# A change to a kernel

A Trainium2 kernel in raw Bass. Each change is traced through the code before it is run; then its result is given, and at the end why.

## The inputs

From the reference program:

~~~python
kernel_name = 'mk_gnn_ffn_d2_gnn_r32_ca5d2a'
~~~

The reference program's inputs, by name, type and shape:

~~~text
x: float32 [3125, 256]
src: int32 [50000]
dst: int32 [50000]
edge_weight: float32 [50000]
L0_gnn_weight: float32 [256, 256]
L0_ffn_router_w: float32 [8, 256]
L0_ffn_w1: float32 [8, 682, 256]
L0_ffn_w2: float32 [8, 256, 682]
L0_ffn_w3: float32 [8, 682, 256]
L1_gnn_W: float32 [256, 256]
L1_gnn_b: float32 [256]
L1_ffn_gamma: float32 [256]
L1_ffn_beta: float32 [256]
L1_ffn_Wr: float32 [256, 8]
L1_ffn_br: float32 [8]
L1_ffn_W1: float32 [8, 256, 512]
L1_ffn_b1: float32 [8, 512]
L1_ffn_W2: float32 [8, 512, 256]
L1_ffn_b2: float32 [8, 256]
~~~

## The kernel

This version passes the check below. Parts that the changes do not touch are left out, as marked.

~~~python
import concourse.bass as bass
from concourse import mybir
from contextlib import ExitStack
FP32 = mybir.dt.float32
FP16 = mybir.dt.float16
BF16 = mybir.dt.bfloat16
I32 = mybir.dt.int32
ALU = mybir.AluOpType
ACT = mybir.ActivationFunctionType
AX = mybir.AxisListType
P = 128
NODES, C = 3125, 256
EDGES = 50000
NT = 26
# ... lines 15 to 18 left out
EC = 392
ELAST = EDGES - (P - 1) * EC
PADKEY = NT * P
NCH = 416
# ... lines 23 to 29 stand in the diff
DU = 14
E8 = 8
H0 = 682
H0C = 6
H0R = H0 - 5 * P
H1 = 512
TT = 56
TP = 4
FT = NT // TP
TR = NT - FT * TP
FIRST = 3
PRE = 4
GP = (EC // (TT // 2) - 2) // 2
EPS = 1e-5
BIG = 3.0e38
HALF = H0 // 2
CLAMPED = "table() limits the offsets to those of the last tile or expert before they are stored"
class Chain:
    def __init__(self, eng, sem):
        self.eng, self.sem, self.n, self.i, self.per, self.start = eng, sem, 0, None, 0, 0
    def __call__(self, ins, wait=True):
        ins.then_inc(self.sem, 1)
        self.n += 1
        if wait:
# ... lines 54 to 60 left out
    def loop(self, count, per, body, lo=0):
        if lo == 0:
            body(0)
            lo = 1
        entry = self.n
        with self.eng.Fori(lo, count) as i:
            self.n, self.i, self.per, self.start = 0, i, per, entry - lo * per
            body(i)
            assert self.n == per, (self.n, per)
            self.i, self.n = None, entry + (count - lo) * per
def after(eng, sem, value):
    if isinstance(value, int) and value <= 0:
        return
    eng.wait_ge(sem, value)
def turns(eng, count, body, peel=1):
    for i in range(peel):
        body(i)
    with eng.Fori(peel, count) as i:
        body(i)
def gnn_moe_program(nc, x_in, src, dst, edge_weight, w_gnn0, router0, w1_0, w2_0, w3_0,
                    w_gnn1, b_gnn1, gamma, beta, wr1, br1, w1_1, b1_1, w2_1, b2_1, out):
    ctx = ExitStack()
    with ctx:
        def sb(name, shape, dt=FP32):
            return ctx.enter_context(nc.sbuf_tensor(name, shape, dt))
        def sem(name):
            return ctx.enter_context(nc.semaphore(name))
# ... lines 88 to 96 left out
        tables = [support_t, u1_t, u2_t]
        X = sb("X", [P, NT * C])
        A = sb("A", [P, NT * C])
        W = sb("W", [P, 34112])
        S = sb("S", [P, 6 * C])
# ... lines 102 to 113 left out
        dinv2 = sb("dinv2", [P, NT])
        mv = sb("mv", [P, NT, 2])
        rstd = sb("rstd", [P, NT])
        stats = S[:, 0:NT // 2 * 6].rearrange("p (t n) -> p t n", n=6)
        small = sb("small", [P, 192])
        istage = sb("istage", [P, 32], I32)
        pstage = sb("pstage", [P, 2, 14])
        x3 = X[:, :].rearrange("p (t c) -> p t c", c=C)
        a3 = A[:, :].rearrange("p (t c) -> p t c", c=C)
        ps = ctx.enter_context(nc.psum_tensor("ps", [P, 8, 512], FP32))
# ... lines 124 to 130 stand in the diff
        key_i, oth_i, t1_i, t2_i = [earr(k).bitcast(I32) for k in range(11, 15)]
        w_f = earr(15)
        assert 16 * EC <= NT * C
        words0 = X[:, 11 * EC:11 * EC + 3 * CP].rearrange("p (t w) -> p t w", w=3)
# ... lines 135 to 141 left out
        ta1, tb1, pos1 = [S[:, k * EC:(k + 1) * EC] for k in range(3)]
        behind1 = S[0:NB, 0:NCH]
# ... lines 144 to 218 left out
        v_signal = small[0:1, 190:191]
        cnt = small[:, 0:26]
# ... lines 221 to 229 left out
        act_step = sem("act_step")
# ... lines 231 to 261 left out
        hop_table = [sem(f"hop{h}_table") for h in range(3)]
        hop_start = [sem(f"hop{h}_start") for h in range(3)]
# ... lines 264 to 268 left out
        proj = [{n: sem(f"proj{k}_{n}") for n in ("xn", "tr", "xt", "mm", "ev")} for k in range(4)]
        support_out = [sem(f"support_out{s}") for s in range(2)]
        routed = sem("routed")
        wgT_ready = sem("wgT_ready")
        dve_to_act = sem("dve_to_act")
        act_to_dve = sem("act_to_dve")
        ffn = [{n: sem(f"ffn{m}_{n}") for n in ("tx", "fT", "h", "act", "hh", "th", "hT", "y", "ys", "bias")} for m in range(2)]
        xs_loaded = [[sem(f"xs{m}_loaded{s}") for s in range(2)] for m in range(2)]
        ys_stored = [[sem(f"ys{m}_stored{s}") for s in range(2)] for m in range(2)]
        y_gathered = [[sem(f"y{m}_gathered{s}") for s in range(TP)] for m in range(2)]
        comb_used = [sem(f"comb{m}_used") for m in range(2)]
        out_done = sem("out_done")
        block = ctx.enter_context(nc.Block())
        NI = NT // 2
        def tile(ap3, t):
            if isinstance(t, int):
                return ap3[:, t, :]
            return ap3[:, bass.ds(t, 1), :].rearrange("p a c -> p (a c)")
        def col(ap2, t):
            return ap2[:, bass.ds(t, 1)] if not isinstance(t, int) else ap2[:, t:t + 1]
        def stores_of(h):
            return 16 * (FT + (1 if h < TR // 2 else 0))
        ON_DVE, ON_PE = (mybir.EngineType.DVE,), (mybir.EngineType.PE,)
        def in_registers(engine, row, lo, n, most):
            part = row[0:1, lo:lo + n] if isinstance(lo, int) else row[0:1, bass.ds(lo, n)]
            _, regs = nc.values_load_multi_w_load_instructions(part, engines=engine, min_val=0, max_val=most,
# ... lines 295 to 300 left out
        def _(sp):
            sp.dma_start(x3[:, 0:NI, :], x_in[0:NI * P, :].rearrange("(t p) c -> p t c", p=P)).then_inc(x_half_loaded[0], 16)
            sp.dma_start(x3[:, NI:FULL, :], x_in[NI * P:FULL * P, :].rearrange("(t p) c -> p t c", p=P)).then_inc(x_half_loaded[1], 16)
# ... lines 304 to 314 left out
                def turn(i, halves=2):
                    for h in range(halves):
                        q = TP * i + 2 * h
                        sp.wait_ge(ready, q + 2)
                        sp.nop(nofuse=True)
                        sp.dma_start(rows[:, q:q + 2, :] if isinstance(q, int) else rows[:, bass.ds(q, 2), :],
                                     from_slots[:, 2 * h:2 * h + 2, :]).then_inc(done[h], 16)
                turns(sp, FT, turn)
                turn(FT, TR // 2)
            store_tiles(support_t, ot, proj[0]["ev"], support_out)
            for h in range(2):
                sp.wait_ge(placed[0][h], 64 * (CP // 8))
            sp.wait_ge(sort_mm, EC - CP)
# ... lines 328 to 340 left out
            def mixture(m):
                yr = y_t[m].rearrange("(t p) c -> t p c", p=P)
                def store(q, s):
                    sp.wait_ge(ffn[m]["ys"], q + 1)
                    sp.nop(nofuse=True)
                    row = yr[q, :, :] if isinstance(q, int) else yr[bass.ds(q, 1), :, :].rearrange("t p c -> (t p) c")
                    sp.dma_start(row, ys[:, s, :]).then_inc(ys_stored[m][s], 16)
                with sp.Fori(0, TT // 2) as i:
                    for s in range(2):
                        store(2 * i + s, s)
            store_tiles(xn_t, xn[1], proj[1]["xn"], xn_stored[0])
# ... lines 352 to 355 left out
            sp.wait_ge(ffn[0]["y"], TT)
            sp.dma_start(wgn, w_gnn1.rearrange("(m p) c -> p m c", p=P)).then_inc(gnn1_loaded, 16)
            sp.dma_start(bg, b_gnn1.rearrange("(a n) -> a n", a=1).to_broadcast([P, C])).then_inc(gnn1_loaded, 16)
            for k in range(2):
                sp.dma_start(gamT[:, k:k + 1], gamma[k * P:(k + 1) * P].rearrange("(p a) -> p a", a=1)).then_inc(gnn1_loaded, 16)
                sp.dma_start(betT[:, k:k + 1], beta[k * P:(k + 1) * P].rearrange("(p a) -> p a", a=1)).then_inc(gnn1_loaded, 16)
# ... lines 362 to 369 stand in the diff
                    for e in range(E8):
                        sp.wait_ge(hops_mm[1], (e + 1) * (NCH // (E8 + 2)))
                        sp.dma_start(W1v[:, e], w1_1[e].rearrange("(k p) n -> p k n", p=P)).then_inc(ffn1_loaded, 16)
                        sp.dma_start(W2v[:, e], w2_1[e].rearrange("(k p) n -> p k n", p=P)).then_inc(ffn1_loaded, 16)
                    sp.dma_start(b1b, b1_1.rearrange("(a e) n -> a (e n)", a=1).to_broadcast([P, E8 * H1])).then_inc(ffn1_loaded, 16)
                    sp.dma_start(b2b, b2_1.rearrange("(a e) n -> a (e n)", a=1).to_broadcast([P, E8 * C])).then_inc(ffn1_loaded, 16)
            store_tiles(xn_t, xn[3], proj[3]["xn"], xn_stored[1])
# ... lines 377 to 382 left out
            for s in range(2):
                sp.wait_ge(support_out[s], stores_of(s))
                for m in range(2):
# ... lines 386 to 392 stand in the diff
            pool.iota(iota_h[:, :], [[1, NCH]], base=0, channel_multiplier=0, allow_small_or_imprecise_dtypes=True).then_inc(pool_step, 1)
            pool.iota(pcol[:, :], [[0, 1]], base=0, channel_multiplier=1, allow_small_or_imprecise_dtypes=True).then_inc(pool_step, 1)
            pch = Chain(pool, pool_step)
            pch.n = 3
            def stage(*pairs):
                for dst_ap, src_ap in pairs:
                    pch(pool.tensor_copy(dst_ap, src_ap), wait=False)
                pch.sync()
                pool.nop(nofuse=True)
            def at(ap, lo, n):
                return ap[:, lo:lo + n] if isinstance(lo, int) else ap[:, bass.ds(lo, n)]
            def hop(h):
                edges = idx_s[0 if h == 0 else 1]
                rows = hop_rows[h]
                def turn(i):
                    for half in range(2):
                        g0 = i * GU + 8 * half
                        after(pool, hops_mm[h], g0 - 8)
                        st = istage[:, 8 * half:8 * half + 8]
                        stage((st, at(edges, g0, 8)))
                        for g in range(8):
                            pool.indirect_dma_start(rows[:, 8 * half + g, :], None, tables[h],
                                                    bass.IndirectOffsetOnAxis(ap=st[:, g:g + 1], axis=0)
                                                    ).then_inc(row_gathered[8 * half + g], 16)
                pch.loop(HT, 2, turn)
            def place(k, places, words, count, n):
                def turn(i):
                    for half in range(2):
                        place_group(k, places, words, i * 2 * n + n * half, half, n, i * (16 * n))
                pch.loop(count, 4, turn)
            def place_group(k, places, words, c0, half, n, done_before):
# ... lines 424 to 428 left out
                for g in range(n):
                    pool.indirect_dma_start(sorted_t[k], bass.IndirectOffsetOnAxis(ap=st[:, g:g + 1], axis=0),
                                            pst[:, g, :], None).then_inc(placed[k][half], 16)
# ... lines 432 to 435 left out
                def turn(i):
                    st = istage[:, 16:18]
                    for s in range(2):
                        after(pool, xs_loaded[m][s], i * 16)
                    stage((st, at(token_of, 2 * i, 2)))
                    for s in range(2):
                        if not (isinstance(i, int) and i == 0):
                            pool.wait_ge(ffn[m]["tx"], 2 * i + (s - 1))
                            pool.nop(nofuse=True)
                        pool.indirect_dma_start(xs[:, s, :], None, xn_t,
                                                bass.IndirectOffsetOnAxis(ap=st[:, s:s + 1], axis=0)
                                                ).then_inc(xs_loaded[m][s], 16)
                        if m == 0:
                            place_group(1, place1A, words1A, i * 2 * GP + (PRE * 2 * (GP + 1) + GP * s), s, GP,
                                        i * (16 * GP) + 16 * PRE * (GP + 1))
                pch.loop(TT // 2, 5 if m == 0 else 1, turn)
            def mixture_gather(m):
                for s in range(2):
                    pool.wait_ge(ys_stored[m][s], 16 * TT // 2)
                def turn(i, halves=2):
                    for h in range(halves):
                        t = TP * i + 2 * h
                        after(pool, comb_used[m], t - 2)
                        st = istage[:, 20 + 4 * h:24 + 4 * h].rearrange("p (k s) -> p k s", k=2)
                        stage((st, gath_i[:, :, t:t + 2] if isinstance(t, int) else gath_i[:, :, bass.ds(t, 2)]))
                        for s in range(2):
                            for k in range(2):
                                pool.indirect_dma_start(yg[:, 2 * h + s, k, :], None, y_t[m],
                                                        bass.IndirectOffsetOnAxis(ap=st[:, k, s:s + 1], axis=0)
                                                        ).then_inc(y_gathered[m][2 * h + s], 16)
                pch.loop(FT, 2, turn)
                turn(FT, TR // 2)
# ... lines 468 to 473 left out
            place(0, t2_i, words0, CP // 8, 4)
            for s in range(2):
                pool.wait_ge(support_out[s], stores_of(s))
            pool.wait_ge(sort_ready[0], 1)
            pool.wait_ge(hop_start[0], 1)
            hop(0)
            pool.wait_ge(kept_loaded, 16)
            place(1, place1A, words1A, PRE, GP + 1)
# ... lines 482 to 490 stand in the diff
        @block.tensor
        def _(pe):
            def project(k, rhs, n):
                sm = proj[k]
                def product(q, s):
                    pe.wait_ge(sm["xt"], q + 1)
                    after(pe, sm["ev"], q - (TP - 1))
                    for b in range(2):
                        last = nc.tensor.matmul(ps[:, TP + s, 0:n], xT[k][:, s, b * P:(b + 1) * P], rhs[:, b, :],
                                                start=(b == 0), stop=(b == 1))
                    last.then_inc(sm["mm"], 1)
                def turn(i, tiles=TP):
                    for s in range(tiles):
                        q = TP * i + s
                        pe.wait_ge(sm["xn"], q + 1)
                        after(pe, sm["xt"], q - (TP - 1))
                        for b in range(2):
                            last = nc.tensor.transpose(ps[:, s, b * P:(b + 1) * P], xn[k][:, s, b * P:(b + 1) * P], ident[:, :])
                        last.then_inc(sm["tr"], 1)
                    if not (isinstance(i, int) and i == 0):
                        for s in range(TP):
                            product(TP * (i - 1) + s, s)
                turns(pe, FT, turn, peel=2)
                turn(FT, TR)
                for s in range(TR):
                    product(TP * FT + s, s)
            def prefix(k, n):
                pe.wait_ge(small_mm_in, k)
                nc.tensor.matmul(ps[:, 7, 0:n], below[:, :], cnt[:, 0:n], start=True, stop=True)
                nc.tensor.matmul(ps[:, 7, 32:32 + n], ones[:, :], cnt[:, 0:n], start=True, stop=True).then_inc(small_mm_out, 1)
# ... lines 521 to 523 left out
            def invert(m):
                for k in range(2):
                    pe.wait_ge(token_onehots, 2 * m + k + 1)
                    for t in range(NB):
                        last = nc.tensor.matmul(ps[:, 6, 0:TT], inv_lane[:, t, :], inv_tile[:, t, :],
                                                start=(k == 0 and t == 0), stop=(k == 1 and t == NB - 1), skip_group_check=True)
                    last.then_inc(token_mm, 1)
            def prep(e):
                for w in range(2):
                    pe.wait_ge(raw_loaded[w], e * 32 + 32)
                    for b in range(2):
                        after(pe, raw_copied, e * 12 + 2 * b + (2 if w else -6))
                        for j in range(H0C):
                            n = P if j < 5 else H0R
                            last = nc.tensor.transpose(ps[:, 2 * b + j // 4, (j % 4) * P:(j % 4) * P + n],
                                                       raw13[0:n, w, j, b * P:(b + 1) * P], ident[0:n, 0:n])
                            if j == 3 or j == 5:
                                last.then_inc(raw_transposed, 1)
                pe.wait_ge(raw_loaded[2], e * 16 + 16)
                after(pe, raw_copied, e * 12)
                for j in range(H0C):
                    n = P if j < 5 else H0R
                    for mb in range(2):
                        last = nc.tensor.transpose(ps[0:n, 4 + j // 2, j % 2 * C + mb * P:j % 2 * C + (mb + 1) * P],
                                                   raw2[:, mb, j * P:j * P + n], ident[:, :])
                    if j % 2:
                        last.then_inc(raw_transposed, 1)
# ... lines 551 to 555 left out
            pe.wait_ge(proj[0]["ev"], NT)
            for b in range(2):
                last = nc.tensor.transpose(ps[:, 4, b * E8:(b + 1) * E8], rwn[:, b * P:(b + 1) * P], ident[0:E8, 0:E8])
            last.then_inc(small_mm_out, 1)
            pe.wait_ge(act_step, 1)
# ... lines 561 to 566 left out
            def sort_columns(i):
                for s in range(SU):
# ... lines 569 to 572 left out
                    for j in range(5):
                        piece = Lh[:, s, j, :] if j < 2 else Lb[:, s, j - 1, :]
                        last = nc.tensor.matmul(ps[:, j, 0:NCH], piece, oc[:, s, :],
                                                start=start, stop=not start, skip_group_check=True)
                    last.then_inc(sort_mm, 1)
            def hop(h):
                rows, oh = hop_rows[h], hop_oh[h]
                def turn(i):
                    for g in range(GU):
                        q = GU * i + g
                        pe.wait_ge(row_gathered[g], i * 16 + (16 * HT * h + 16))
                        pe.wait_ge(hops_oh[h], q + 1)
                        after(pe, hops_added[h], q - 3)
                        nc.tensor.matmul(ps[:, g % 4, 0:C], oh[:, g % 4, :], rows[:, g, :],
                                         start=True, stop=True).then_inc(hops_mm[h], 1)
# ... lines 588 to 596 left out
            def mixture(m):
# ... lines 598 to 601 left out
                def turn_x(q, s, i):
                    pe.wait_ge(xs_loaded[m][s], i * 16 + 16)
                    for b in range(2):
                        last = nc.tensor.transpose(ps[:, 6, b * P:(b + 1) * P], xs[:, s, b * P:(b + 1) * P], ident[:, :])
                    last.then_inc(sm["tx"], 1)
                def turn_h(q):
                    pe.wait_ge(sm["hh"], q + 1)
                    for j in range(nj):
                        n = rows_of(j)
                        last = nc.tensor.transpose(ps[0:n, 4 + j // 4, (j % 4) * P:(j % 4 + 1) * P], hh[:, j * P:j * P + n], ident[:, :])
                    last.then_inc(sm["th"], 1)
                def up(q, e):
                    pe.wait_ge(sm["fT"], q + 1)
                    if m == 0:
                        for part in range(4):
                            for b in range(2):
                                at = b * 2 * H0 + part * HALF
                                last = nc.tensor.matmul(ps[:, part, 0:HALF], fT[:, b * P:(b + 1) * P],
                                                        W13[:, bass.ds(e * W13N + at, HALF)], start=(b == 0), stop=(b == 1))
                        last.then_inc(sm["h"], 1)
                    else:
                        for b in range(2):
                            last = nc.tensor.matmul(ps[:, 0, :], fT[:, b * P:(b + 1) * P],
                                                    W1b[:, bass.ds(e * (2 * H1) + b * H1, H1)], start=(b == 0), stop=(b == 1))
                        last.then_inc(sm["h"], 1)
                def down(q, e, count=None):
                    pe.wait_ge(sm["hT"], q + 1)
                    after(pe, sm["ys"], q)
# ... lines 630 to 635 left out
                    for j in range(nj):
                        n = rows_of(j)
                        last = nc.tensor.matmul(ps[:, 7, 0:C], hT[0:n, j * P:(j + 1) * P],
                                                w[0:n, bass.ds(e * n_w + j * C, C)], start=(j == 0), stop=(j == nj - 1))
# ... lines 640 to 655 stand in the diff
            turns(pe, (EC - CP) // SU, sort_columns)
            hop(0)
            pe.wait_ge(act_step, 1)
            project(1, rwT, E8)
# ... lines 660 to 664 left out
            for b in range(2):
                for mb in range(2):
                    last = nc.tensor.transpose(ps[:, b, mb * P:(mb + 1) * P], wgn[:, mb, b * P:(b + 1) * P], ident[:, :])
            last.then_inc(small_mm_out, 1)
# ... lines 669 to 671 left out
            project(2, wgT, C)
            project(3, wr_s, E8)
            prefix(6, E8)
            invert(1)
            pe.wait_ge(routed, 2)
            pe.wait_ge(ffn1_loaded, 16 * (2 * E8 + 2))
            mixture(1)
# ... lines 679 to 690 stand in the diff
                        act.wait_ge(sm["tr"], q + 1)
                        after(act, sm["mm"], q - (TP - 1))
                        if k == 3:
# ... lines 694 to 707 stand in the diff
                              scale=gamT[:, b:b + 1], bias=betT[:, b:b + 1])
                return last
            def root(k):
                act.wait_ge(dve_to_act, k)
                AF(rstd[:, :], rstd[:, :], ACT.Sqrt).then_inc(act_to_dve, 1)
            def load_raw(part, e):
                if part < 2:
                    t = (w1_0, w3_0)[part]
                    tv = t[e, :, :] if isinstance(e, int) else t[bass.ds(e, 1), :, :].rearrange("a h c -> (a h) c")
                    act.dma_start(raw13[:, part, 0:5, :], tv[0:5 * P, :].rearrange("(j p) c -> p j c", p=P)).then_inc(raw_loaded[part], 16)
                    act.dma_start(raw13[0:H0R, part, 5, :], tv[5 * P:H0, :]).then_inc(raw_loaded[part], 16)
                else:
                    tv = w2_0[e, :, :] if isinstance(e, int) else w2_0[bass.ds(e, 1), :, :].rearrange("a c h -> (a c) h")
                    act.dma_start(raw2, tv.rearrange("(m p) h -> p m h", p=P)).then_inc(raw_loaded[2], 16)
            def prep(e, last=False):
                def next_raw(part):
# ... lines 724 to 727 left out
                for w in range(2):
                    for b in range(2):
                        for half in range(2):
                            n += 1
                            width = 512 if half == 0 else H0 - 512
                            at = b * 2 * H0 + w * H0 + half * 512
# ... lines 734 to 736 left out
                            AF(W13[:, bass.ds(e * W13N + at, width)] if not isinstance(e, int) else W13[:, e * W13N + at:e * W13N + at + width],
                               ps[:, 2 * b + half, 0:width], ACT.Copy).then_inc(raw_copied, 1)
                for j0, j1, r, bank, at in ((0, 2, P, 4, 0), (2, 4, P, 5, 0), (4, 5, P, 6, 0), (5, 6, H0R, 6, C)):
# ... lines 740 to 744 left out
                    AF(W2[0:r, bass.ds(e * W2N + j0 * C, width)] if not isinstance(e, int) else W2[0:r, e * W2N + j0 * C:e * W2N + j0 * C + width],
                       ps[0:r, bank, at:at + width], ACT.Copy).then_inc(raw_copied, 1)
            for part in range(3):
# ... lines 748 to 754 stand in the diff
                prep(e)
            with act.Fori(FIRST, E8 - 1) as e:
                prep(e)
            prep(E8 - 1, last=True)
            def weigh(i):
                for s in range(SU):
                    q = SU * i + s
                    act.wait_ge(sort_onehot_plain, q + 1)
                    after(act, sort_mm, q - SU + 1)
                    for j, part in enumerate((wh_f, wm_f, wl_f)):
                        last = AF(Lb[:, s, 1 + j, :], Lb[:, s, 0, :], ACT.Copy, scale=col(part, q + CP))
                    last.then_inc(sort_weighted, 1)
            turns(act, (EC - CP) // SU, weigh)
            def mixture(m):
                sm = ffn[m]
                def transposed_x(q):
                    act.wait_ge(sm["tx"], q + 1)
                    if m == 1:
                        scale_shift(fT, ps[:, 6, 0:C]).then_inc(sm["fT"], 1)
                    else:
                        AF(fT, ps[:, 6, 0:C], ACT.Copy).then_inc(sm["fT"], 1)
                def transposed_h(q):
                    act.wait_ge(sm["th"], q + 1)
                    if m == 0:
                        AF(hT[:, 0:512], ps[:, 4, :], ACT.Copy)
                        AF(hT[:, 512:640], ps[:, 5, 0:P], ACT.Copy)
                        AF(hT[0:H0R, 640:768], ps[0:H0R, 5, P:2 * P], ACT.Copy).then_inc(sm["hT"], 1)
                    else:
                        AF(hT[:, 0:512], ps[:, 4, :], ACT.Copy).then_inc(sm["hT"], 1)
                def nonlinear(q):
                    if m == 0:
                        act.wait_ge(sm["h"], q + 1)
                        for part in range(2):
                            AF(sil[:, part * HALF:(part + 1) * HALF], ps[:, part, 0:HALF], ACT.Silu).then_inc(sm["act"], 1)
# ... lines 789 to 805 stand in the diff
            act.wait_ge(small_mm_out, 7)
            AF(wgT[:, 0, :], ps[:, 0, 0:C], ACT.Copy)
            AF(wgT[:, 1, :], ps[:, 1, 0:C], ACT.Copy).then_inc(wgT_ready, 1)
# ... lines 809 to 826 stand in the diff
        @block.vector
        def _(dve):
            V = nc.vector
            ch = Chain(dve, dve_step)
            loop = ch.loop
            MID_TURN = -(-NI // TP)
            def half_stats(half):
                for t in range(NI):
                    ch(V.bn_stats(stats[:, t, :], x3[:, NI * half + t, :]), wait=False)
                ch.sync()
                for t in range(NI):
                    ch(V.bn_aggr(mv[:, NI * half + t, :], stats[:, t, :]), wait=False)
                ch.sync()
            def inverse_root(k):
                V.tensor_scalar(rstd[:, :], mv[:, :, 1], EPS, None, ALU.add).then_inc(dve_to_act, 1)
                dve.wait_ge(act_to_dve, k)
                ch(V.reciprocal(rstd[:, :], rstd[:, :]))
            def layernorm_stats(k, loaded=None, first=0):
                for half in range(first, 2):
                    if loaded:
                        dve.wait_ge(loaded[half], 16 + 16 * half)
                    half_stats(half)
                inverse_root(k)
            def normalise(t, out_ap, scale):
                return V.tensor_scalar(out_ap, tile(x3, t), mv_mean(t), col(scale, t), ALU.subtract, ALU.mult)
            def mv_mean(t):
                return mv[:, bass.ds(t, 1), 0:1].rearrange("p a b -> p (a b)") if not isinstance(t, int) else mv[:, t, 0:1]
            ch(V.memset(small[:, :], 0.0), wait=False)
# ... lines 855 to 861 left out
            def give(i, tiles=TP):
                for s in range(tiles):
                    q = TP * i + s
                    after(dve, proj[0]["tr"], q - (TP - 1))
                    normalise(q, xn[0][:, s, :], rstd).then_inc(proj[0]["xn"], 1)
# ... lines 867 to 875 left out
            def offsets_begin(below_t):
                ch(V.tensor_tensor(padn[0:NB, 0:NB], incl[0:NB, 0:NB], ident[0:NB, 0:NB], ALU.mult))
                ch(V.tensor_reduce(small[0:NB, 188:189], padn[0:NB, 0:NB], AX.X, ALU.add))
                V.tensor_scalar(below_t, iota_h[0:NB, 0:NCH], float(P), small[0:NB, 188:189], ALU.mult, ALU.is_ge).then_inc(small_mm_in, 1)
# ... lines 880 to 884 left out
            def split_key(key, low_out, tile_out, low_i, tile_i):
                ch(V.tensor_scalar(tile_i, key, 7, None, ALU.arith_shift_right), wait=False)
                ch(V.tensor_scalar(low_i, key, P - 1, None, ALU.bitwise_and))
                ch(V.tensor_copy(tile_out, tile_i), wait=False)
# ... lines 889 to 894 left out
            def offsets(k, row):
                ch(V.memset(goff[k][:, 0:2], 0), wait=False)
                ch(V.tensor_scalar(goff[k][:, 2:NCH + 2], ps[row:row + 1, 7, 64:64 + NCH], float(NB - 1), float(C), ALU.min, ALU.mult))
            dve.wait_ge(proj[0]["xn"], NT)
# ... lines 899 to 903 left out
            ch(V.tensor_scalar(oth_f, oth_i, -float(MID), None, ALU.add), wait=False)
            for b in range(NB):
                ch(V.tensor_scalar((t1_f, t2_f, pos_f, lane_f)[b % 4], key_f, float(b), None, ALU.is_equal, ALU.add,
                                   accum_out=cnt[:, b:b + 1]), wait=(b % 4 == 3))
# ... lines 908 to 915 left out
            for n, part in enumerate((low_f, oth_f, w_f)):
                ch(V.tensor_copy(words0[:, :, n], part[:, 0:CP]), wait=False)
# ... lines 918 to 923 left out
            ch(V.tensor_scalar(t2_i, t1_i, P - 1, None, ALU.bitwise_and), wait=False)
# ... lines 925 to 950 left out
            V.memset(A[:, :], 0.0).then_inc(hop_start[0], 1)
            dve.wait_ge(hop_start[0], 1)
            def hop(h):
                e = 0 if h == 0 else 1
                oh = hop_oh[h]
                def onehot(q, g):
                    after(dve, hops_mm[h], q - 3)
                    if h == 0:
                        ins = V.tensor_scalar(oh[:, g % 4, :], iota_f[:, :], col(low_s[e], q), col(wgt_s, q), ALU.is_equal, ALU.mult)
                    else:
                        ins = V.tensor_scalar(oh[:, g % 4, :], iota_f[:, :], col(low_s[e], q), None, ALU.is_equal)
                    ins.then_inc(hops_oh[h], 1)
# ... lines 963 to 969 left out
                def turn(i, beside=()):
                    for g in range(GU):
                        q = GU * i + g
                        if g % 8 == 0:
                            offs = offsets_of(q)
                        onehot(q, g)
                        if not (isinstance(i, int) and i == 0 and g < 2):
                            add(q - 2, (g - 2) % GU, offs[g % 8])
                        if g in beside:
                            beside[g](i)
# ... lines 980 to 996 left out
            def second_words(i):
                dve.wait_ge(edges_loaded[1], 64)
                ch(V.tensor_copy(words1[:, :, 1], ta1.bitcast(I32)), wait=False)
                split_key(place1, words1[:, :, 0], key1, tb1.bitcast(I32), pos1.bitcast(I32))
            def second_count(n):
                def count(i):
                    b = 5 * i - 5 + n
                    ch(V.tensor_scalar(tb1, key1, iota_f[:, bass.ds(b, 1)], None, ALU.is_equal, ALU.add,
                                       accum_out=cnt[:, bass.ds(b, 1)]))
# ... lines 1006 to 1018 left out
            def second_places(i):
# ... lines 1020 to 1025 left out
                ch(V.scalar_tensor_tensor(tb1, key1, float(NT), ta1, ALU.is_equal, ALU.mult))
# ... lines 1027 to 1035 left out
            def route_project(k):
                m = 0 if k == 1 else 1
                def turn(i, tiles=TP):
                    for s in range(tiles):
                        q = TP * i + s
                        after(dve, proj[k]["tr"], q - (TP - 1))
# ... lines 1042 to 1049 stand in the diff
                    got = ps[:, TP:TP + n, 0:E8]
                    if k == 1:
                        V.tensor_copy(dstt, got).then_inc(proj[k]["ev"], n)
# ... lines 1053 to 1060 stand in the diff
                return v.rearrange("p (t a) -> p t a", a=1).to_broadcast([P, NT, E8])
            def masks(val, drop):
                ch(V.tensor_copy(wrev, iota_f[:, 0:E8]))
                ch(V.tensor_scalar(wrev, wrev, -1.0, float(E8), ALU.mult, ALU.add))
                wb = wrev.rearrange("p (a e) -> p a e", a=1).to_broadcast([P, NT, E8])
                for k in range(2):
                    ch(V.tensor_reduce(v1 if k == 0 else v2, val, AX.X, ALU.max))
                    ch(V.tensor_tensor(ta, val, bc(v1 if k == 0 else v2), ALU.is_equal))
                    ch(V.tensor_tensor(ta, ta, wb, ALU.mult))
# ... lines 1070 to 1072 left out
                    if k == 0:
                        ch(V.tensor_scalar(ta, Mk, -drop, None, ALU.mult))
# ... lines 1075 to 1080 left out
            def places(m):
                V.tensor_reduce(cnt[:, 0:E8], MS, AX.X, ALU.add).then_inc(small_mm_in, 1)
# ... lines 1083 to 1089 left out
                ch(V.tensor_scalar(gath_i[:, :, :].rearrange("p k t -> p (k t)"), fpos, -1.0, 0.0, ALU.add, ALU.max), wait=False)
# ... lines 1091 to 1099 left out
                for k in range(2):
# ... lines 1101 to 1104 left out
                    ch(V.tensor_tensor(inv_tile, iota_h[:, 0:TT].rearrange("p (a n) -> p a n", a=1).to_broadcast([P, NB, TT]),
                                       spread(tiles, TT), ALU.is_equal), wait=False)
                    ch(V.tensor_tensor(inv_lane, iota_h[:, 0:P].rearrange("p (a n) -> p a n", a=1).to_broadcast([P, NB, P]),
                                       spread(lanes, P), ALU.is_equal))
                    V.tensor_tensor(inv_tile, inv_tile, spread(v1b[:, 0:NB], TT), ALU.mult).then_inc(token_onehots, 1)
# ... lines 1110 to 1114 left out
                V.tensor_scalar(token_of[:, :], ps[:, 6, 0:TT], float(MID), None, ALU.add).then_inc(token_ready, 1)
            def combine(m):
                def turn(i, tiles=TP):
                    for s in range(tiles):
                        t = TP * i + s
                        dve.wait_ge(y_gathered[m][s], i * 32 + 32)
                        ch(V.scalar_tensor_tensor(tile(x3, t), yg[:, s, 0, :], col(gate[:, 0, :], t), tile(x3, t), ALU.mult, ALU.add))
                        V.scalar_tensor_tensor(tile(x3, t), yg[:, s, 1, :], col(gate[:, 1, :], t), tile(x3, t), ALU.mult, ALU.add).then_inc(comb_used[m], 1)
# ... lines 1123 to 1134 left out
            V.tensor_tensor(tb, lg, bc(v1), ALU.subtract).then_inc(dve_to_act, 1)
            dve.wait_ge(act_to_dve, 3)
# ... lines 1137 to 1146 left out
            def mixture(m):
                sm = ffn[m]
                def some(arr, lo, n):
                    part = arr[:, lo:lo + DU] if isinstance(lo, int) else arr[:, bass.ds(lo, DU)]
                    return part.rearrange("p (t a) -> p t a", a=1).to_broadcast([P, DU, n])
                def hidden(q):
                    if m == 0:
                        for part in range(2):
                            dve.wait_ge(sm["act"], q * 2 + (part + 1))
                            ins = V.tensor_tensor(hh[:, part * HALF:(part + 1) * HALF], sil[:, part * HALF:(part + 1) * HALF],
                                                  ps[:, 2 + part, 0:HALF], ALU.mult)
                        ins.then_inc(sm["hh"], 1)
                    else:
                        e = in_registers(ON_DVE, eoff, q, 1, E8 - 1)[0]
                        dve.wait_ge(sm["h"], q + 1)
                        V.tensor_tensor(sil[:, 0:H1], ps[:, 0, :], b1b[:, bass.ds(e * H1, H1)], ALU.add).then_inc(sm["bias"], 1)
# ... lines 1163 to 1173 left out
                def turn(i):
                    if m == 0:
                        after(dve, sm["y"], 2 * i - 1)
                        V.tensor_tensor(low_oh, iota_h[:, 1:P + 1].rearrange("p (a n) -> p a n", a=1).to_broadcast([P, DU, P]),
                                        some(words1A[:, :, 0], i * DU, P), ALU.is_equal)
                        V.tensor_tensor(tile_oh, iota_h[:, 0:NT].rearrange("p (a n) -> p a n", a=1).to_broadcast([P, DU, NT]),
                                        some(key1A, i * DU, NT), ALU.is_equal).then_inc(counted_onehot, 1)
                    for s in range(2):
                        q = 2 * i + s
                        hidden(q)
                        if s == 1:
                            result(q - 1, 0, i)
                        elif not (isinstance(i, int) and i == 0):
                            result(q - 1, 1, i - 1)
                turns(dve, TT // 2, turn, peel=2)
                result(TT - 1, 1, TT // 2 - 1)
            ch(V.memset(dinv2[:, :], 1.0))
# ... lines 1191 to 1193 left out
            ch(V.tensor_scalar(low_s[1][:, :], back1[:, :, 0], -1.0, None, ALU.add), wait=False)
            V.tensor_copy(idx_s[1][:, :], back1[:, :, 1]).then_inc(sort_ready[1], 1)
            ch(V.reciprocal(dinv2[:, :], dinv2[:, :]))
# ... lines 1197 to 1233 stand in the diff
            def add_logits(i):
                for s in range(2):
                    t = 2 * i + s
                    ch(V.scalar_tensor_tensor(tile(x3, t), tile(a3, t), col(rstd, t), tile(x3, t), ALU.add, ALU.add), wait=False)
            loop(NI, 2, add_logits)
            ch.sync()
            layernorm_stats(6)
            route_project(3)
            masks(lg, BIG)
            V.tensor_tensor(v3, v2, v1, ALU.subtract).then_inc(dve_to_act, 1)
            dve.wait_ge(act_to_dve, 7)
            ch(V.tensor_scalar(v1, v3, 1.0, None, ALU.add))
            ch(V.reciprocal(gate[:, 0, :], v1))
            ch(V.tensor_tensor(gate[:, 1, :], v3, gate[:, 0, :], ALU.mult))
            places(1)
            mixture(1)
            combine(1)
# ... lines 1251 to 1273 left out
~~~

## The check

Each version is built for the chip and then run in the instruction-level simulator with its race detector on. The run must end, and the outputs must be finite and agree with the reference within bounds. A version can fail by a data race, a semaphore race, a deadlock, NaN or inf, wrong values, a read of memory that it has not written, or a refusal by the build. The simulator fills memory that was never written with NaN and refuses most reads of bytes that still belong to an earlier tile.

## Change 1, to the kernel above

~~~diff
--- before.py
+++ after.py
@@ -23,7 +23,7 @@
 RANK_AT = 6
 GU = 16
 HT = NCH // GU
-CP = 168
+CP = 176
 SLOTS = P * NCH
 MID = 1600
 SU = 4
@@ -124,7 +124,7 @@
         def slots(area, at):
             return area[:, at:at + TP * C].rearrange("p (s c) -> p s c", s=TP)
         ot = slots(S, 0)
-        exp_out = S[:, 0:2 * C].rearrange("p (s c) -> p s c", s=2)
+        exp_out = slots(S, 0)
         def earr(k):
             return X[:, k * EC:(k + 1) * EC]
         key_f, low_f, oth_f, wh_f, wm_f, wl_f, lane_f, chunk_f, pos_f, t1_f, t2_f = [earr(k) for k in range(11)]
@@ -362,8 +362,10 @@
             sp.dma_start(wr_s, wr1.rearrange("(k p) e -> p k e", p=P)).then_inc(gnn1_loaded, 16)
             sp.dma_start(br_s, br1.rearrange("(a n) -> a n", a=1).to_broadcast([P, E8])).then_inc(gnn1_loaded, 16)
             for h in (1, 2):
-                sp.wait_ge(hop_start[h], 1)
-                sp.dma_start(tables[h].rearrange("(t p) c -> p t c", p=P), a3).then_inc(hop_table[h], 16)
+                for half in range(2):
+                    sp.wait_ge(hop_start[h], half + 1)
+                    sp.dma_start(tables[h].rearrange("(t p) c -> p t c", p=P)[:, half * NI:(half + 1) * NI, :],
+                                 a3[:, half * NI:(half + 1) * NI, :]).then_inc(hop_table[h], 16)
                 if h == 1:
                     W1v = W1b.rearrange("p (e k n) -> p e k n", e=E8, k=2)
                     W2v = W2b.rearrange("p (e k n) -> p e k n", e=E8, k=4)
@@ -386,7 +388,7 @@
                     sp.wait_ge(ys_stored[m][s], 16 * TT // 2)
                     sp.wait_ge(xn_stored[m][s], stores_of(s))
             for h in (1, 2):
-                sp.wait_ge(hop_table[h], 16)
+                sp.wait_ge(hop_table[h], 32)
         @block.gpsimd
         def _(pool):
             pool.iota(iota_f[:, :], [[1, P]], base=0, channel_multiplier=0, allow_small_or_imprecise_dtypes=True).then_inc(pool_step, 1)
@@ -482,9 +484,9 @@
             mixture_rows(0)
             mixture_gather(0)
             pool.wait_ge(sort_ready[1], 1)
-            pool.wait_ge(hop_table[1], 16)
+            pool.wait_ge(hop_table[1], 32)
             hop(1)
-            pool.wait_ge(hop_table[2], 16)
+            pool.wait_ge(hop_table[2], 32)
             hop(2)
             mixture_rows(1)
             mixture_gather(1)
@@ -640,16 +642,20 @@
                     last.then_inc(sm["y"], 1)
                 def expert(q):
                     return in_registers(ON_PE, eoff, q, 1, E8 - 1)[0]
-                def turn(i):
+                def turn(i, last=False):
                     for s in range(2):
                         q = 2 * i + s
-                        turn_x(q, s, i)
-                        if not (isinstance(i, int) and s == 0):
+                        first = isinstance(i, int) and i == 0 and s == 0
+                        if not first:
                             turn_h(q - 1)
                         up(q, expert(q))
-                        if not (isinstance(i, int) and s == 0):
+                        if not (last and s == 1):
+                            turn_x(q + 1, 1 - s, i + s)
+                        if not first:
                             down(q - 1, expert(q - 1), i if m == 0 and s == 1 else None)
-                turns(pe, TT // 2, turn)
+                turn_x(0, 0, 0)
+                turns(pe, TT // 2 - 1, turn)
+                turn(TT // 2 - 1, last=True)
                 turn_h(TT - 1)
                 down(TT - 1, expert(TT - 1))
             pe.wait_ge(raw_copied, 12 * E8)
@@ -679,12 +685,17 @@
         @block.scalar
         def _(act):
             AF = nc.scalar.activation
-            def project(k, evacuate):
+            def evacuation(q, s, n):
+                act.wait_ge(proj[0]["mm"], q + 1)
+                after(act, support_out[s // 2], n * 16)
+                AF(ot[:, s, :], ps[:, TP + s, 0:C], ACT.Copy).then_inc(proj[0]["ev"], 1)
+            def exps(q, s, n):
+                act.wait_ge(proj[2]["ev"], q + 1)
+                after(act, act_step, q - (TP - 2))
+                AF(exp_out[:, s, :], tile(a3, q), ACT.Exp, bias=col(rstd, q), accum_out=col(dinv2, q)).then_inc(act_step, 1)
+            def project(k, evacuate=None):
+                late = 2 if k == 2 else 1
                 sm = proj[k]
-                def evacuation(q, s, n):
-                    act.wait_ge(sm["mm"], q + 1)
-                    after(act, support_out[s // 2], n * 16)
-                    AF(ot[:, s, :], ps[:, TP + s, 0:C], ACT.Copy).then_inc(sm["ev"], 1)
                 def turn(i, tiles=TP):
                     for s in range(tiles):
                         q = TP * i + s
@@ -694,14 +705,15 @@
                             scale_shift(xT[k][:, s, :], ps[:, s, 0:C]).then_inc(sm["xt"], 1)
                         else:
                             AF(xT[k][:, s, :], ps[:, s, 0:C], ACT.Copy).then_inc(sm["xt"], 1)
-                    if evacuate and not (isinstance(i, int) and i == 0):
+                    if evacuate and not (isinstance(i, int) and i < late):
                         for s in range(TP):
-                            evacuation(TP * (i - 1) + s, s, i - 1)
-                turns(act, FT, turn, peel=2)
+                            evacuate(TP * (i - late) + s, s, i - late)
+                turns(act, FT, turn, peel=3)
                 turn(FT, TR)
                 if evacuate:
-                    for s in range(TR):
-                        evacuation(TP * FT + s, s, FT)
+                    for i in range(FT + 1 - late, FT + 1):
+                        for s in range(TP if i < FT else TR):
+                            evacuate(TP * i + s, s, i)
             def scale_shift(out_ap, in_ap):
                 for b in range(2):
                     last = AF(out_ap[:, b * P:(b + 1) * P], in_ap[:, b * P:(b + 1) * P], ACT.Identity,
@@ -748,7 +760,7 @@
                 load_raw(part, 0)
             prep(0)
             root(1)
-            project(0, True)
+            project(0, evacuation)
             act.wait_ge(small_mm_out, 1)
             AF(rwT[:, :, :].rearrange("p k e -> p (k e)"), ps[:, 4, 0:2 * E8], ACT.Copy).then_inc(act_step, 1)
             for e in range(1, FIRST):
@@ -789,17 +801,23 @@
                     else:
                         act.wait_ge(sm["bias"], q + 1)
                         AF(hh[:, 0:H1], sil[:, 0:H1], ACT.Gelu).then_inc(sm["hh"], 1)
-                def turn(i):
+                def turn(i, last=False):
                     for s in range(2):
                         q = 2 * i + s
-                        transposed_x(q)
-                        if not (isinstance(i, int) and s == 0):
+                        if not (isinstance(i, int) and i == 0 and s == 0):
                             transposed_h(q - 1)
-                        nonlinear(q)
-                turns(act, TT // 2, turn)
+                        if m == 0:
+                            nonlinear(q)
+                        if not (last and s == 1):
+                            transposed_x(q + 1)
+                        if m == 1:
+                            nonlinear(q)
+                transposed_x(0)
+                turns(act, TT // 2 - 1, turn)
+                turn(TT // 2 - 1, last=True)
                 transposed_h(TT - 1)
             root(2)
-            project(1, False)
+            project(1)
             act.wait_ge(dve_to_act, 3)
             AF(ta, tb, ACT.Exp).then_inc(act_to_dve, 1)
             mixture(0)
@@ -809,18 +827,11 @@
             act.wait_ge(dve_to_act, 4)
             AF(dinv[:, :], dinv2[:, :], ACT.Sqrt)
             root(4)
-            project(2, False)
-            act.wait_ge(dve_to_act, 5)
-            def exps(i):
-                for s in range(2):
-                    t = 2 * i + s
-                    after(act, act_step, t)
-                    AF(exp_out[:, s, :], tile(a3, t), ACT.Exp, bias=col(rstd, t), accum_out=col(dinv2, t)).then_inc(act_step, 1)
-            turns(act, NI, exps)
+            project(2, exps)
             act.wait_ge(act_step, 1 + NT)
             AF(dinv2[:, :], dinv2[:, :], ACT.Ln).then_inc(act_to_dve, 1)
             root(6)
-            project(3, False)
+            project(3)
             act.wait_ge(dve_to_act, 7)
             AF(v3, v3, ACT.Exp).then_inc(act_to_dve, 1)
             mixture(1)
@@ -1042,8 +1053,8 @@
                         if s % 2 == 0:
                             after(dve, xn_stored[m][s // 2], i * 16)
                         normalise(q, xn[k][:, s, :], rstd).then_inc(proj[k]["xn"], 1)
-                    if not (isinstance(i, int) and i == 0):
-                        take(TP * (i - 1), TP)
+                    if not (isinstance(i, int) and i < 2):
+                        take(TP * (i - 2), TP)
                 def take(q, n):
                     dve.wait_ge(proj[k]["mm"], q + n)
                     dstt = lg[:, bass.ds(q, n), :] if not isinstance(q, int) else lg[:, q:q + n, :]
@@ -1053,8 +1064,9 @@
                     else:
                         V.tensor_tensor(dstt, got, br_s.rearrange("p (a e) -> p a e", a=1).to_broadcast([P, n, E8]),
                                         ALU.add).then_inc(proj[k]["ev"], n)
-                turns(dve, FT, turn)
+                turns(dve, FT, turn, peel=2)
                 turn(FT, TR)
+                take(TP * (FT - 1), TP)
                 take(TP * FT, TR)
                 dve.wait_ge(proj[k]["ev"], NT)
             def bc(v):
@@ -1197,37 +1209,38 @@
             combine(0)
             layernorm_stats(4, first=1)
             ch(V.tensor_tensor(cnt, rstd[:, :], dinv[:, :], ALU.mult))
-            def scaled(i):
-                for s in range(2):
-                    t = 2 * i + s
-                    ch(normalise(t, tile(a3, t), cnt), wait=False)
-            loop(NI, 2, scaled)
-            V.memset(v_signal, 0.0).then_inc(hop_start[1], 1)
+            for t in range(NT):
+                ins = normalise(t, tile(a3, t), cnt)
+                if t % NI == NI - 1:
+                    ins.then_inc(hop_start[1], 1)
+            dve.wait_ge(hop_start[1], 2)
             hop(1)
-            def rescale(i):
-                for s in range(2):
-                    t = 2 * i + s
-                    ch(V.tensor_scalar(tile(a3, t), tile(a3, t), col(dinv2, t), None, ALU.mult), wait=False)
-            loop(NI, 2, rescale)
-            V.memset(v_signal, 0.0).then_inc(hop_start[2], 1)
+            for half in range(2):
+                part = a3[:, half * NI:(half + 1) * NI, :]
+                by = dinv2[:, half * NI:(half + 1) * NI].rearrange("p (t a) -> p t a", a=1).to_broadcast([P, NI, C])
+                V.tensor_tensor(part, part, by, ALU.mult).then_inc(hop_start[2], 1)
+            dve.wait_ge(hop_start[2], 2)
             hop(2)
             def logits(i, tiles=TP):
                 for s in range(tiles):
                     t = TP * i + s
                     after(dve, proj[2]["tr"], t - (TP - 1))
                     V.tensor_scalar(xn[2][:, s, :], tile(a3, t), col(dinv, t), None, ALU.mult).then_inc(proj[2]["xn"], 1)
-                if not (isinstance(i, int) and i == 0):
+                if not (isinstance(i, int) and i < 2):
                     for s in range(TP):
-                        take_logits(TP * (i - 1) + s, s)
+                        take_logits(TP * (i - 2) + s, s)
             def take_logits(t, s):
                 dve.wait_ge(proj[2]["mm"], t + 1)
                 ch(V.tensor_tensor(tile(a3, t), ps[:, TP + s, 0:C], bg, ALU.add))
                 V.tensor_reduce(col(rstd, t), tile(a3, t), AX.X, ALU.max, negate=True).then_inc(proj[2]["ev"], 1)
-            loop(FT, TP, logits)
+            logits(0)
+            logits(1)
+            loop(FT, TP, logits, lo=2)
             logits(FT, TR)
+            for s in range(TP):
+                take_logits(TP * (FT - 1) + s, s)
             for s in range(TR):
                 take_logits(TP * FT + s, s)
-            V.memset(v_signal, 0.0).then_inc(dve_to_act, 1)
             dve.wait_ge(proj[2]["ev"], NT)
             dve.wait_ge(act_to_dve, 5)
             ch(V.tensor_tensor(rstd[:, :], rstd[:, :], dinv2[:, :], ALU.subtract))
~~~

### Trace

1. Hunks in the diff's order.
- `CP` goes from 168 to 176: touches the `words0` width, the `place(0, ...)` trip count and the sort-column trips.
- `exp_out` becomes `slots(S, 0)`: four slots in S[0:1024] instead of two.
- SP stores `tables[h]` in two halves, waiting on `hop_start[h]` at 1 and 2; `hop_table[h]` now reaches 32.
- The end-of-kernel and Pool waits on `hop_table` go from 16 to 32.
- PE `mixture`: `turn_x(q + 1)` moves ahead (bank 6, `xs`, semaphores `tx`, `fT`), and the last turn is peeled.
- ACT `project` takes an evacuation function; `exps` is folded into `project(2, ...)`; `late` is 2 for k == 2.
- ACT `mixture` is reordered to match PE.
- ACT drops `act.wait_ge(dve_to_act, 5)` and the old `exps` loop.
- DVE `route_project` takes logits two turns late.
- DVE scaling and rescaling are rewritten, `logits` gets lag 2, and `V.memset(v_signal, 0.0).then_inc(dve_to_act, 1)` is removed.

2. `CP` = 176. `words0` spans 4312 to 4312 + 528 = 4840, inside arrays 11 and 12 (4312 to 5096), as 4816 did. `place` runs 22 turns of 8 columns = 176 columns, and SP's wait `64 * (CP // 8)` is 1408 = 22 × 4 × 16 per half. The rest is 392 - 176 = 216 = 54 × 4, so `turns(..., (EC - CP) // SU, ...)` divides exactly. The printed counts agree.

3. Table halves. `ins.then_inc(hop_start[1], 1)` fires at t = 12 and t = 25, as `t % NI == NI - 1` with NI = 13. VectorE's queue is strict FIFO, so the value 1 covers tiles 0 to 12. SP's first DMA reads tiles 0 to 12 while DVE writes 13 to 25: disjoint bytes. For h = 2 each half is one `tensor_tensor` with its own increment, and the shapes [P, 13, 256] match the broadcast. Both DMAs increment `hop_table[h]` by 16; could a wait at 32 pass early? Only their sum reaches 32, which means both landed in full. `dve.wait_ge(hop_start[h], 2)` replaces the chain sync before `hop`. This closes.

4. PE and ACT `mixture`. First trip: `turn_x(0, 0, 0)`; then q = 0: `up(0)`, `turn_x(1, 1, 0)`; q = 1: `turn_h(0)`, `up(1)`, `turn_x(2, 0, 1)` waiting `xs_loaded[m][0]` >= 32, `down(0)`. Last turn i = 27: q = 54 issues `turn_x(55, 1, 27)`, and q = 55 skips it. Total 56. Does bank 6 get overwritten while ACT reads it? `up(q)` waits `fT` >= q + 1 before `turn_x(q + 1)`, so the read is done. Does ACT overwrite `fT` under `up(q)`? `tx` of q + 1 is raised by a transpose issued after `up(q)`, and matmuls complete in program order according to the Trainium skill's TensorE page. No printed conflict.

5. Waits in `mixture`. PE at q goes `turn_h(q-1)`, `up(q)`, `turn_x(q+1)`, `down(q-1)`; ACT for m = 0 goes `transposed_h(q-1)`, `nonlinear(q)`, `transposed_x(q+1)`. `down(q-1)` needs `hT` from ACT's first step, and `up(q+1)` needs `fT` from its last. For m = 1 the two last ACT steps swap, and `nonlinear(q)` needs only `bias`, which needs `h`. No cycle. The counting matmul inside `down` (lines 630 to 635) is left out; its bank and its treatment of an integer `count` of 27 stay undecided.

6. Lag 2 in projection 2. Is there a cycle among PE, ACT and DVE? In PE turn i, `product(4(i-1)+s)` waits `ev` >= 4(i-1)+s-3, meaning logits of turn i-2 through slot s. DVE supplies these in its turn i, after giving `xn` of turn i, which waits only for transposes of turn i-1. ACT turn i writes `xT` after `mm` >= 4i+s-3, which PE turn i produces from `xT` of turn i-1. ACT's `exps` for turn i-2 follows and waits on that `ev`. Every edge points back. Tail: FT = 6, TR = 2; turn 6 takes group 4, then `take_logits` runs group 5 and the two leftovers, 26 tiles in all. ACT likewise runs groups 5 and 6 after its turns. `route_project` also ends with group 5 and then TR.

7. Slots of `exps`. `act_step` is 1 from `rwT`. Tile q reuses the slot of q - 4, whose completion makes `act_step` 1 + (q - 3) = q - 2, and `after(act, act_step, q - (TP - 2))` waits for q - 2. Final value 1 + 26 = 27, matching `act.wait_ge(act_step, 1 + NT)`. `tile(a3, q)` and `col(rstd, q)` are covered by `ev` >= q + 1, raised by the reduction that writes `rstd`. `dinv2` was last read by the rescale before `hop(2)`, and DVE waited `hop_start[2]` >= 2 before producing any logits. Whether S[512:1024] meets `xn[2]` or `xT[2]` is decided in lines left out.

8. Chain counts. `loop(FT, TP, logits, lo=2)` follows `logits(0)` and `logits(1)`, which make no chained call; every later turn makes 4, matching `per` = 4.

9. The removed block. The old ACT wait `act.wait_ge(dve_to_act, 5)` went together with DVE's `memset` increment. Are other waits on `dve_to_act` numbered past 5? Printed DVE increments, in order, in the old code:
- `inverse_root(1)`: 1
- `inverse_root(2)`: 2
- `V.tensor_tensor(tb, lg, ...)`: 3
- `inverse_root(4)`: 4
- `memset` of `v_signal`: 5
- `inverse_root(6)`: 6
- `V.tensor_tensor(v3, v2, v1, ...)`: 7

The old ACT waits use exactly 1, 2, 3, 4, 5, 6, 7. With the memset gone, the increment of `inverse_root(6)` raises the semaphore to 5, not 6.

10. Are the consumers renumbered? ACT still has `root(6)` as a context line, and `root` runs `act.wait_ge(dve_to_act, k)`, so it waits for 6. DVE still has `layernorm_stats(6)`, whose `inverse_root(6)` increments once and then runs `dve.wait_ge(act_to_dve, 6)`. On the other semaphore, ACT's Ln makes `act_to_dve` 5, so 6 comes only from `root(6)`. The next increment of `dve_to_act`, on `v3`, lies after DVE's wait, `route_project(3)` and `masks`. So ACT waits for 6 at value 5, and DVE waits for 6 at value 5.

11. Could another increment supply the missing one? The diff prints DVE without a gap from `combine(0)` through `rstd - dinv2`, and `add_logits` to `layernorm_stats(6)` follows in print; no added line increments `dve_to_act`. A spare increment in an older omitted line would have let `root(6)` run one step early in the passing version, before `rstd` was prepared. The numbering by k excludes that. The suspicion stands.

12. Weighing. The circular wait between `root(6)` and `inverse_root(6)` is met on every schedule, after hops 1 and 2. Earlier failures remain possible only in omitted lines (the count bank, the S areas); no printed line shows one. The forecast is a hang: ACT and DVE wait on each other, with SP, PE and Pool held behind `project(3)`.

Verdict before the run: it deadlocks (chance of passing: 3 in 100).

### Result

The version deadlocked.

~~~text
DeadlockException: Deadlock detected!
simulate(): machine quiescent with 35 timeline(s) still parked — deadlock:
  core 0 I-1293: parked on SemWait { wait: SyncWait { sync_type: semaphore, id: 127, ant_name: Some("token_ready"), wait_mode: sem_ge_imm, wait_value: Some(2), wait_reg: None }, receive_overhead_ns: 8 }
  core 0 I-224: parked on SemWait { wait: SyncWait { sync_type: semaphore, id: 194, ant_name: Some("proj3_xn"), wait_mode: sem_ge_imm, wait_value: Some(2), wait_reg: None }, receive_overhead_ns: 0 }
  core 0 I-3721: parked on SemWait { wait: SyncWait { sync_type: semaphore, id: 194, ant_name: Some("proj3_xn"), wait_mode: sem_ge_imm, wait_value: Some(1), wait_reg: None }, receive_overhead_ns: 29 }
  core 0 I-5214: parked on SemWait { wait: SyncWait { sync_type: semaphore, id: 203, ant_name: Some("dve_to_act"), wait_mode: sem_ge_imm, wait_value: Some(6), wait_reg: None }, receive_overhead_ns: 8 }
[cut]
~~~

## Trying a fix

Steps 9 and 10 found this: I-5214 is parked on `dve_to_act` at 6, the wait of `root(6)`. The cut message's `proj3_xn` and `token_ready` waits lie downstream. ACT's last two waits must drop to 5 and 6; renumbering keeps the removed `memset` removed.

~~~diff
--- before.py
+++ after.py
@@ -831,7 +831,7 @@
             act.wait_ge(act_step, 1 + NT)
             AF(dinv2[:, :], dinv2[:, :], ACT.Ln).then_inc(act_to_dve, 1)
-            root(6)
+            root(5)
             project(3)
-            act.wait_ge(dve_to_act, 7)
+            act.wait_ge(dve_to_act, 6)
             AF(v3, v3, ACT.Exp).then_inc(act_to_dve, 1)
             mixture(1)
~~~

The increment in `inverse_root(6)` makes 5 and releases ACT, whose Sqrt brings `act_to_dve` to 6; the increment on `v3` makes 6 and releases the last Exp, which brings it to 7. DVE's own waits keep their numbers. The remaining risk lies behind the hang: `project(3)` and `mixture(1)` have not run in this form, and left-out lines place their tiles. Their siblings for m = 0 got through, so passing is likely. Chance of passing: 88 in 100.

The patched version passed the check.

The run confirms the renumbering of ACT's two later waits on `dve_to_act`, and that `project(3)` and `mixture(1)` end with correct values behind them. It was not run on a chip. The patch cures the fault and gives up no part of the change. Another place to mend is DVE: one more increment of `dve_to_act` before `inverse_root(6)` would keep the old numbers, at the price of the signal that the change removed.

## Why change 1 failed

The deciding rule comes from the code: a `wait_ge` on an absolute count passes only when the increments made add up to at least its number; those of `dve_to_act` that are printed are by 1. Before the change each increment of `dve_to_act` had an ACT wait of the same number, and the `memset` supplied the fifth. A chip would hang too; the Trainium skill's page on debugging hangs lists unsatisfiable semaphore waits as a cause. Not run on a chip.

The trace in hindsight. The forecast was right, by the true cause. Steps 9 and 10 decided it.

Step 9 is false in "Printed DVE increments, in order": the calls giving 1 and 2 are not printed. Five of its seven entries are printed; the first two are inferred from ACT's `root(1)` and `root(2)`. The count still holds.

Step 3 infers from a FIFO queue that value 1 covers tiles 0 to 12; it names no source, and queue order alone does not state completion. The patched version keeps that increment. Step 3 also says that `dve.wait_ge(hop_start[h], 2)` replaces a chain sync before `hop`; the removed lines hold no `ch.sync()`, so the wait is new there.

Steps 5 and 7 left the counting matmul and the S areas open on left-out lines. The patched version keeps those changes, so the simulator accepts them; that says nothing about a chip.

To carry over. When a change removes one increment of a semaphore whose waits are absolute counts, recount every later wait on it, and the counter running the other way, on both engines.
